# A change to a kernel

A Trainium2 kernel in raw Bass. Each change is traced through the code before it is run; then its result is given, and at the end why.

## The inputs

From the reference program:

~~~python
kernel_name = 'mk_prb_d1_jaxref_r4_476f96'
~~~

The reference program's inputs, by name, type and shape:

~~~text
L0_attn_u: float32 [1, 2048, 512]
L0_attn_in_proj_w: float32 [2320, 512]
L0_attn_conv_w: float32 [1280, 4]
L0_attn_conv_b: float32 [1280]
L0_attn_dt_bias: float32 [16]
L0_attn_A_log: float32 [16]
L0_attn_D_skip: float32 [16]
L0_attn_norm_w: float32 [1024]
L0_attn_out_proj_w: float32 [512, 1024]
L0_ffn_w_gate_router: float32 [8, 512]
L0_ffn_w_gate_proj: float32 [8, 192, 512]
L0_ffn_w_up_proj: float32 [8, 192, 512]
L0_ffn_w_down_proj: float32 [8, 512, 192]
~~~

## The kernel

This version passes the check below. Parts that the changes do not touch are left out, as marked.

~~~python
from contextlib import ExitStack
import concourse.bass as bass
from concourse import mybir
ALU = mybir.AluOpType
ACT = mybir.ActivationFunctionType
AX = mybir.AxisListType
F32 = mybir.dt.float32
F32R = mybir.dt.float32r
BF16 = mybir.dt.bfloat16
U32 = mybir.dt.uint32
I32 = mybir.dt.int32
P = 128
TOKENS, D = 2048, 512
KD = D // P
INNER, STATE, HEADS, HD, TAPS = 1024, 128, 16, 64, 4
XB = INNER // P
CB = XB + 2
E, F = 8, 192
FH = F // 2
T = TOKENS // P
G = T // 2
GT = 2 * P
C = HEADS + E
J = 2 * T + E - 1
# ... lines 25 to 29 left out
EPS = 1e-5
BIG = 1.0e30
class Area:
    def __init__(self, nc, start, end):
        self.nc, self.at, self.end = nc, start, end
    def __call__(self, name, shape, dt=F32):
        size = SIZES[dt]
        for n in shape[1:]:
            size *= n
        at, self.at = self.at, self.at + (size + 31) // 32 * 32
        assert self.at <= self.end, (name, self.at, self.end)
        return self.nc.alloc_sbuf_tensor_at(name, shape, dt, offset=at)
def block(nc, x, w_in, w_dtr, w_out, conv_w, conv_b, dt_bias, a_log, d_skip, norm_w,
          w_gu, w_down, ident_in, tri_in, stri_in, row_in, part_in, out):
    ctx = ExitStack()
    with ctx:
        def sem(name):
            return ctx.enter_context(nc.semaphore(name))
        def dram(name, shape):
            return nc.dram_tensor(name, shape, F32, kind="Internal").ap()
        xn_d = dram("xn_d", (TOKENS, D))
        xt_d = dram("xt_d", (G, P, KD, GT))
        cs_d = dram("cs_d", (T, HEADS, P))
        y_d = dram("y_d", (J * P, D))
        start = (nc.sbuf_base + 63) // 32 * 32
        top = nc.sbuf_usable_end // 32 * 32
        weights_size = E * (KD * 2 * F + 2 * D) * 2 * 4
        lasting = Area(nc, start, top)
        ident = lasting("ident", [P, P])
        tri = lasting("tri", [P, P])
        cs_tok = lasting("cs_tok", [P, T, HEADS])
        dt_tok = lasting("dt_tok", [P, T, HEADS])
        slot_u = lasting("slot_u", [P, 2, T], U32)
        prob = lasting("prob", [P, 2, T])
        idx = lasting("idx", [P, J], U32)
        eidx = lasting("eidx", [1, J], I32)
        packed = lasting("packed", [1, (J - 3) // 2], I32)
        wts = Area(nc, top - weights_size, top)
        guh = wts("guh", [P, E, KD, 2 * F], F32R)
        gul = wts("gul", [P, E, KD, 2 * F], F32R)
        dh = wts("dh", [FH, E, 2, D], F32R)
        dl = wts("dl", [FH, E, 2, D], F32R)
        gu_size, d_size = KD * 2 * F * 4, 2 * D * 4
        odd_stage = (Area(nc, top - weights_size + E * gu_size + (E - 1) * gu_size, top)("gur1", [P, KD, 2 * F]),
                     Area(nc, top - d_size, top)("dr1", [FH, 2, D]))
# ... lines 75 to 80 stand in the diff
                                w_gu, w_down, ident_in, tri_in, stri_in, row_in, part_in, xn_d, xt_d, cs_d,
# ... lines 82 to 95 stand in the diff
    body(0, 0, 0)
    with eng.Fori(0, (n - 1 - last) // 2) as i:
        body(i * 2 + 1, 1, i)
# ... lines 99 to 101 left out
class Chain:
    def __init__(self, eng, semaphore):
        self.eng, self.semaphore, self.n = eng, semaphore, 0
    def after(self):
        if self.n:
            self.eng.wait_ge(self.semaphore, self.n)
    def step(self, ins):
        ins.then_inc(self.semaphore, 1)
# ... lines 110 to 112 left out
def front(nc, area, sem, x, w_dtr_in, dt_bias, a_log, w_gu, w_down, ident_in, tri_in, stri_in, row_in, part_in,
          xn_d, xt_d, cs_d, ident, tri, cs_tok, dt_tok, slot_u, prob, idx, eidx, packed, guh, gul, dh, dl,
          odd_stage, front_done):
    with ExitStack() as ctx:
        sb = area
        def pb(name, shape):
            return ctx.enter_context(nc.psum_tensor(name, shape, F32))
# ... lines 120 to 133 left out
        over = Area(nc, area.at, area.end)
# ... lines 135 to 150 left out
        end = over("end", [P, E])
# ... lines 152 to 173 left out
        w_in = [sem(f"ew_in{i}") for i in range(2)]
        w_hi = sem("ew_hi")
        w_lo = sem("ew_lo")
# ... lines 177 to 209 left out
        def sync(sp):
            sp.dma_start(xin[0][:, :, :], xr[0]).then_inc(x_in[0], 16)
            sp.dma_start(ident[:, :], ident_in).then_inc(consts_in, 16)
            sp.dma_start(wr[:, :, :], w_dtr_in).then_inc(consts_in, 16)
            sp.dma_start(row[:, :], row_in.broadcast_to([P, ROW_N])).then_inc(consts_in, 16)
            sp.dma_start(bias_bc[:, :], dt_bias.broadcast_to([P, HEADS])).then_inc(consts_in, 16)
            sp.dma_start(alog_bc[:, :], a_log.broadcast_to([P, HEADS])).then_inc(consts_in, 16)
            sp.dma_start(tri[:, :], tri_in).then_inc(consts_in, 16)
            sp.dma_start(stri[:, :], stri_in).then_inc(consts_in, 16)
            sp.dma_start(part[:, :], part_in).then_inc(consts_in, 16)
            sp.dma_start(xin[1][:, :, :], xr[1]).then_inc(x_in[1], 16)
            def body(q, par):
                sp.wait_ge(xn_done, q + 1)
                sp.dma_start(xnr[q], xin[par][:, :, :]).then_inc(xn_out, 16)
                sp.wait_ge(xt_done, q * 2 + 2)
                sp.dma_start(xt_d[q], xt[par][:, :, :]).then_inc(xt_out[par], 16)
                if not static(q, NQ - 2, NQ - 1):
                    sp.wait_ge(xn_out, q * 16 + 16)
                    sp.dma_start(xin[par][:, :, :], xr[q + 2]).then_inc(x_in[par], 16)
            body(0, 0)
            body(1, 1)
            with sp.Fori(0, (NQ - 4) // 2) as i:
                body(i * 2 + 2, 0)
                body(i * 2 + 3, 1)
            body(NQ - 2, 0)
            body(NQ - 1, 1)
            for i in range(2):
                sp.wait_ge(xt_out[i], 16 * (NQ // 2) + i * 16)
            sp.wait_ge(xn_out, 16 * NQ)
            sp.sem_inc(rows_stored, 1)
            sp.wait_ge(ct_copied, 4)
            sp.dma_start(cs_d.rearrange("t h l -> h t l"), cst_rows[:, :, :]).then_inc(cs_out, 16)
            sp.wait_ge(cs_out, 16)
        def gpsimd(pool):
            pool.memset(nhalf[:, :], -0.5).then_inc(nh_done, 1)
            pool.wait_ge(nh_done, 1)
            for i in range(2):
                pool.dma_start(gur[i][:, :, :], w_gu[i]).then_inc(w_in[i], 16)
                pool.dma_start(dr[i][:, :, :], w_down[i]).then_inc(w_in[i], 16)
            def body(q, par, r):
                pool.wait_ge(mv_done, q + 1)
                pool.tensor_tensor(rstd[:, :], veps[:, :], nhalf[:, :], ALU.pow).then_inc(rstd_done, 1)
                if not static(q, 0, NQ - 1):
                    pool.wait_ge(w_lo, q * 2)
                    pool.dma_start(gur[1 - par][:, :, :], w_gu[q + 1]).then_inc(w_in[1 - par], 16)
                    pool.dma_start(dr[1 - par][:, :, :], w_down[q + 1]).then_inc(w_in[1 - par], 16)
            by_twos(pool, NQ, body)
        def scalar(act):
            act.wait_ge(consts_in, 16 * 8)
            act.activation(a_bc[:, :], alog_bc[:, :], ACT.Exp).then_inc(a_done, 1)
            def body(q, par, r):
                act.wait_ge(w_in[par], r * 32 + 32)
                act.copy(guh[:, bass.ds(q, 1), :, :].rearrange("p e k n -> p (e k) n"), gur[par][:, :, :]
                         ).then_inc(w_hi, 1)
                act.copy(dh[:, bass.ds(q, 1), :, :].rearrange("p e k n -> p (e k) n"), dr[par][:, :, :]
                         ).then_inc(w_hi, 1)
                if not static(q, 0):
                    act.wait_ge(r_done, q - 1 + CR)
                    act.wait_ge(xt_out[par], r * 16 + par * 16)
                for j in range(2):
                    act.wait_ge(tr_done, q * 2 + j + 1)
                    act.copy(xt[par][:, :, j * P:(j + 1) * P], pt[j][:, :, :]).then_inc(xt_done, 1)
            by_twos(act, NQ, body)
            act.wait_ge(b1, 1)
            act.activation(big[1][:, :, :], big[1][:, :, :], ACT.Exp).then_inc(e1, 1)
            act.wait_ge(b2, 1)
            act.activation(t1[2][:, :], t1[2][:, :], ACT.Exp).then_inc(e2, 1)
            act.wait_ge(cs_ready, 1)
            act.copy(cs_tok[:, :, :], pcs[:, :, :]).then_inc(cs_copied, 1)
            for k in range(4):
                act.wait_ge(ct_done, k + 1)
                act.copy(cst_rows[:, 4 * k:4 * k + 4, :], pct[:, :, :]).then_inc(ct_copied, 1)
        def vector(dve):
            dve.sem_inc(xt_out[1], 16)
            def statistics(q, par, r):
# ... lines 285 to 287 left out
                at = q * 6 + 2
                dve.wait_ge(st_chain, at)
                even, odd = stats[par][:, :, 1], stats[par][:, :, 4]
                dve.tensor_tensor(mv[:, :, 0], even, odd, ALU.add).then_inc(st_chain, 1)
                dve.tensor_tensor(mv[:, :, 1], even, odd, ALU.subtract).then_inc(st_chain, 1)
                dve.tensor_tensor(veps[:, :], stats[par][:, :, 2], stats[par][:, :, 5], ALU.add).then_inc(st_chain, 1)
                dve.wait_ge(st_chain, at + 3)
# ... lines 295 to 297 left out
                dve.tensor_scalar(veps[:, :], veps[:, :], 1.0 / D, EPS, ALU.mult, ALU.add).then_inc(st_chain, 1)
                dve.wait_ge(st_chain, at + 4)
                dve.tensor_tensor(veps[:, :], veps[:, :], mv[:, :, 1], ALU.add).then_inc(mv_done, 1)
# ... lines 301 to 305 left out
            def body(q, par, r):
                dve.wait_ge(rstd_done, q + 1)
                for j in range(2):
                    ins = dve.tensor_scalar(xin[par][:, j, :], xin[par][:, j, :], mv[:, j, 0:1], rstd[:, j:j + 1],
                                            ALU.subtract, ALU.mult)
                ins.then_inc(xn_done, 1)
# ... lines 312 to 314 left out
                dve.wait_ge(w_hi, q * 2 + 2)
                dve.tensor_tensor(gul[:, bass.ds(q, 1), :, :].rearrange("p e k n -> p (e k) n"), gur[par][:, :, :],
                                  guh[:, bass.ds(q, 1), :, :].rearrange("p e k n -> p (e k) n").bitcast(F32),
                                  ALU.subtract).then_inc(w_lo, 1)
                dve.tensor_tensor(dl[:, bass.ds(q, 1), :, :].rearrange("p e k n -> p (e k) n"), dr[par][:, :, :],
                                  dh[:, bass.ds(q, 1), :, :].rearrange("p e k n -> p (e k) n").bitcast(F32),
                                  ALU.subtract).then_inc(w_lo, 1)
# ... lines 322 to 327 left out
            dve.wait_ge(w_lo, 2 * E)
# ... lines 329 to 389 left out
            dve.tensor_tensor(m2[:, :], p2[:, :], m1[:, :], ALU.subtract).then_inc(b2, 1)
# ... lines 391 to 393 left out
            step, at = 1, 0
            for k in (9, 7, 5):
# ... lines 396 to 400 left out
                step, at = step * 2, 1 - at
# ... lines 402 to 405 left out
            dve.tensor_tensor(earlier[:, step + 1:, :], sums[at][:, step:T - 1, :], sums[at][:, 0:T - 1 - step, :],
                              ALU.add).then_inc(picks_done, 1)
# ... lines 408 to 464 left out
            low, high = slice(0, (J - 3) // 2), slice(1, (J - 1) // 2)
# ... lines 466 to 494 left out
        def tensor(pe):
            pe.wait_ge(consts_in, 16 * 8)
            pe.sem_inc(r_done, CR)
            def project(q, par):
# ... lines 499 to 508 left out
                pe.transpose(prt[:, 1, :], rt[:, P:2 * P], ident[0:C, 0:C]).then_inc(rtr_done, 1)
# ... lines 510 to 547 left out
def experts(nc, area, sem, w_in, win_stage, stage_in, xn_d, y_d, ident, idx, eidx, packed, guh, gul, dh, dl, front_done):
    with ExitStack() as ctx:
        sb = area
        def pb(name, shape):
            return ctx.enter_context(nc.psum_tensor(name, shape, F32))
# ... lines 553 to 568 left out
        xg_in = [sem(f"xg_in{i}") for i in range(2)]
# ... lines 570 to 581 left out
        y_out = [sem(f"y_out{i}") for i in range(2)]
        y_t = y_d.rearrange("(j p) d -> j p d", p=P)
        def sync(sp):
            sp.wait_ge(front_done, 1)
            def body(j, par, r):
                sp.wait_ge(y_done, j + 1 + CR)
                sp.dma_start(y_t[j], yo[par][:, :]).then_inc(y_out[par], 16)
                if static(j, 0):
# ... lines 590 to 597 stand in the diff
            pool.wait_ge(front_done, 1)
            def body(j, par, r):
                pool.wait_ge(xtr, j + CR - 1) if not static(j, 0) else None
                pool.tensor_copy(ic[par][:, :], idx[:, bass.ds(j, 1)]).then_inc(ic_done, 1)
                pool.wait_ge(ic_done, j + 1)
                pool.sem_inc(ic_ready, 1)
                pool.indirect_dma_start(xg[par][:, :], None, xn_d,
                                        bass.IndirectOffsetOnAxis(ap=ic[par][:, 0:1], axis=0)).then_inc(xg_in[par], 16)
            by_twos(pool, J, body, 2)
        def scalar(act):
            act.sem_inc(y_done, CR)
            def high(j, par):
                act.wait_ge(xtr, j + 1 + CR)
                act.copy(xgh[par][:, :, :], px[par][:, :, :]).then_inc(x_hi, 1)
            def result(j, par, r):
                act.wait_ge(down, j + 1 + CR)
                act.wait_ge(y_out[par], r * 16 + 16)
                act.copy(yo[par][:, :], pd[par][:, :]).then_inc(y_done, 1)
            def body(j, par, r):
                act.wait_ge(gu, j + 1)
                act.wait_ge(hg_done, j + CR)
                act.activation(th[:, :], pg[par][:, 0:F], ACT.Tanh, scale=0.5).then_inc(th_done, 1)
                if not static(j, J - 2, J - 1):
                    high(j + 2, par)
                if not static(j, 0):
                    result(j - 1, 1 - par, r - 1 + par)
                act.wait_ge(htr, j + 1)
                act.copy(hh[par][:, :, :], ph[par][:, :, :]).then_inc(h_hi, 1)
            high(0, 0)
            high(1, 1)
            by_twos(act, J, body, 2)
            result(J - 1, (J - 1) % 2, (J - 1) // 2)
        def vector(dve):
            dve.wait_ge(front.cs_out, 16)
            dve.sem_inc(front_done, 1)
            for s in (hg_done, x_lo):
                dve.sem_inc(s, CR)
            dve.sem_inc(h_lo, 2)
            dve.sem_inc(h_done, 2)
            for i in range(2):
                dve.sem_inc(y_out[i], 16)
            def low(j, par):
                dve.wait_ge(x_hi, j + 1)
                dve.tensor_tensor(xgl[par][:, :, :], px[par][:, :, :], xgh[par][:, :, :].bitcast(F32),
                                  ALU.subtract).then_inc(x_lo, 1)
            def body(j, par, r):
                dve.wait_ge(th_done, j + 1)
                dve.scalar_tensor_tensor(out=hg[:, :], in0=th[:, :], scalar=1.0, in1=pg[par][:, 0:F],
                                         op0=ALU.add, op1=ALU.mult).then_inc(hg_done, 1)
                dve.wait_ge(hg_done, j + 1 + CR)
                dve.wait_ge(htr, j) if not static(j, 0) else None
                dve.tensor_tensor(h[:, :], hg[:, :], pg[par][:, F:2 * F], ALU.mult).then_inc(h_done, 1)
                if not static(j, J - 2, J - 1):
                    low(j + 2, par)
                dve.wait_ge(h_hi, j + 1)
                dve.tensor_tensor(hl[par][:, :, :], ph[par][:, :, :], hh[par][:, :, :].bitcast(F32),
                                  ALU.subtract).then_inc(h_lo, 1)
            low(0, 0)
            low(1, 1)
            by_twos(dve, J, body, 2)
        def tensor(pe):
            pe.sem_inc(xtr, CR)
            pe.sem_inc(down, CR)
            pe.wait_ge(front_done, 1)
            def turn(j, par, r):
                pe.wait_ge(xg_in[par], r * 16 + 16)
# ... lines 664 to 695 left out
            def body(j, par, r):
# ... lines 697 to 702 left out
                elif par == 1:
                    both[:] = [pe.value_load(packed[0:1, bass.ds(r, 1)], min_val=0, max_val=E ** 4 - 1)]
                    before, following = both[0] & (E - 1), (both[0] >> 6) & (E - 1)
                else:
                    before, following = (both[0] >> 3) & (E - 1), (both[0] >> 9) & (E - 1)
# ... lines 708 to 714 left out
            both = []
            first = expert_of(0)
            turn(0, 0, 0)
            turn(1, 1, 0)
# ... lines 719 to 726 stand in the diff
    NP = len(PAIRS)
    assert NP == NX + NZ
    TAKEN = ((0, 1, 2, 3), (4, 5, 6, 7, 8))
    with ExitStack() as ctx:
# ... lines 731 to 739 stand in the diff
        y = over("y", [P, XB, P])
        ysq = over("ysq", [P, XB, P])
        xl1 = over("xl1", [P, KD, GT], F32R)
        wh = sb("wh", [P, KD, (CB + XB) * P], F32R)
        wl = sb("wl", [P, KD, (CB + XB) * P], F32R)
        wo = sb("wo", [P, XB, D])
        conv_w = sb("conv_w", [P, CB, TAPS])
        conv_b = sb("conv_b", [P, CB])
        d_skip = sb("d_skip", [P, XB])
        norm_w = sb("norm_w", [P, XB])
        ones = sb("ones", [P, 1])
# ... lines 751 to 758 stand in the diff
        e2 = sb("e2", [P, XB, P])
        cst = [sb(f"cst{i}", [P, HEADS]) for i in range(2)]
        dec = [sb(f"dec{i}", [P, HEADS]) for i in range(2)]
# ... lines 762 to 764 left out
        carry = sb("carry", [P, XB, 2, HD])
        var = sb("var", [P, 1])
        rstd = sb("rstdy", [P, 1])
        res = sb("res", [P, D])
        ya = [sb(f"ya{i}", [P, D]) for i in range(2)]
        pwt = sb("pwt", [P, 2])
        sidx = sb("sidx", [P, 2], U32)
        o = sb("o", [P, D])
        pi = [pb(f"pi{i}", [P, 2, GT]) for i in range(2)]
        pxb = [pb(f"pxb{i}", [P, 4, P]) for i in range(2)]
# ... lines 775 to 783 stand in the diff
        xg_in = [sem(f"xt_in{i}") for i in range(2)]
        xh_done = sem("xh_done")
        xl_done = sem("xl_done")
# ... lines 787 to 829 left out
        ss = sem("ss")
        var_done = sem("var_done")
        rstd_done = sem("rstd_done_m")
# ... lines 833 to 847 stand in the diff
            sp.dma_start(norm_w[:, :], norm_w_in).then_inc(c_in, 16)
            def load_x(g, par):
                sp.dma_start(xl[par][:, :, :].bitcast(F32), xt_d[g]).then_inc(xg_in[par], 16)
            def load_decays(t, c):
                sp.dma_start(m[c][:, :, :], cs_d[t].unsqueeze(0).broadcast_to([P, HEADS, P])).then_inc(bc_in[c], 16)
            def load_decays2(t):
                for half in range(2):
                    sp.dma_start(e2[half * HD:(half + 1) * HD, :, :],
                                 cs_d[t][half * XB:(half + 1) * XB, :].unsqueeze(0).broadcast_to([HD, XB, P])
                                 ).then_inc(e2_in, 16)
# ... lines 858 to 866 stand in the diff
                for c in range(2):
                    t = g * 2 + c
                    if not static(t, T - 1):
                        sp.wait_ge(ydiag, t * 2 + CR)
                        load_decays(t + 1, 1 - c)
                    if c == 0 and not static(g, G - 2, G - 1):
                        sp.wait_ge(in_full, g * NP + NP + CR)
                        load_x(g + 2, par)
                    elif c == 0 and static(g, G - 2):
                        sp.wait_ge(in_full, g * NP + NP + CR)
                        sp.sem_inc(xg_in[par], 16)
# ... lines 878 to 885 left out
                body(i * 2 + 2, 0)
                body(i * 2 + 3, 1)
            body(G - 2, 0)
# ... lines 889 to 901 stand in the diff
                pool.wait_ge(tree, t * 3 + 4)
                pool.tensor_tensor(ysq[:, 0:2, :], ysq[:, 0:2, :], ysq[:, 2:4, :], ALU.add).then_inc(tree, 1)
                pool.wait_ge(tree, t * 3 + 5)
                pool.tensor_tensor(ysq[:, 0:1, :], ysq[:, 0:1, :], ysq[:, 1:2, :], ALU.add).then_inc(tree, 1)
            def factor(t):
                pool.wait_ge(var_done, t + 1 + CR)
                pool.wait_ge(o_done, t + CR)
                pool.tensor_tensor(rstd[:, :], var[:, :], nhalf[:, :], ALU.pow).then_inc(rstd_done, 1)
            def body(g, par):
                for c in range(2):
# ... lines 912 to 916 left out
                    pool.tensor_tensor(xdd[:, :, :, :], xdt[:, :, :, :],
                                       dec[c][:, :].rearrange("p (a b) -> p b a", a=2).unsqueeze(3)
                                       .broadcast_to([P, XB, 2, HD]), ALU.mult).then_inc(xdd_done, 1)
# ... lines 920 to 926 left out
                    pool.sem_inc(sidx_ready, 1)
# ... lines 928 to 934 left out
                    pool.tensor_tensor(carry[:, :, :, :], carry[:, :, :, :],
                                       cd[c][:, :].rearrange("p (a b) -> p b a", a=2).unsqueeze(3)
                                       .broadcast_to([P, XB, 2, HD]), ALU.mult).then_inc(cdec, 1)
                    pool.wait_ge(yd, t * 2 + 2 + CR)
                    pool.wait_ge(ye, t * 2 + 2 + CR)
                    pool.tensor_tensor(y[:, :, :], y[:, :, :], e2[:, :, :], ALU.add).then_inc(yadd, 1)
# ... lines 941 to 947 left out
        def stage_act(act, g, n, par):
            convolved, i = PAIRS[n]
            act.wait_ge(in_full, g * NP + n + 1 + CR)
            if convolved:
                if i == 0:
                    act.wait_ge(ctap, g * (3 * CB) + CR)
                    act.copy(raw[:, :, 0:HALO], raw[:, :, GT:GT + HALO]).then_inc(halo, 1)
                    act.wait_ge(halo, g + 1)
                act.copy(raw[:, 2 * i:2 * i + 2, HALO:HALO + GT], pi[n % 2][:, :, :]).then_inc(inx_free, 1)
                act.wait_ge(inx_free, g * NX + i + 1 + CR)
                for b in (2 * i, 2 * i + 1):
                    act.activation(xs[par][:, b, :], raw[:, b, 0:GT], ACT.Identity, bias=conv_b[:, b:b + 1],
                                   scale=conv_w[:, b, 0:1]).then_inc(tap, 1)
# ... lines 961 to 963 left out
            convolved, i = PAIRS[n - 1]
            if n and convolved:
                act.wait_ge(ctap, g * (3 * CB) + 6 * i + 6 + CR)
# ... lines 967 to 969 left out
        def stage_dve(dve, g, n, par):
            convolved, i = PAIRS[n]
            if convolved:
                for k in range(1, TAPS):
                    for b in (2 * i, 2 * i + 1):
                        if k == 1:
                            dve.wait_ge(tap, g * CB + b + 1)
                        else:
                            dve.wait_ge(ctap, g * (3 * CB) + 6 * i + 2 * (k - 1) + (b - 2 * i) - 1 + CR)
                        dve.scalar_tensor_tensor(out=xs[par][:, b, :], in0=raw[:, b, k:k + GT],
                                                 scalar=conv_w[:, b, k:k + 1], in1=xs[par][:, b, :],
                                                 op0=ALU.mult, op1=ALU.add).then_inc(ctap, 1)
            else:
                dve.wait_ge(tz_done, g * NZ + i + 1)
                zz = zs[par][:, 2 * i:2 * i + 2, :]
                dve.scalar_tensor_tensor(out=zz, in0=zz, scalar=1.0, in1=pi[n % 2][:, :, :],
                                         op0=ALU.add, op1=ALU.mult).then_inc(inz_free, 1)
            convolved, i = PAIRS[n - 1]
# ... lines 988 to 992 left out
        def split_act(act, g, par, r):
            act.wait_ge(xg_in[par], r * 16 + 16)
            act.copy(xh[par][:, :, :], xl[par][:, :, :].bitcast(F32)).then_inc(xh_done, 1)
        def split_dve(dve, g, par):
            dve.wait_ge(xh_done, g + 1)
            dve.tensor_tensor(xl[par][:, :, :], xl[par][:, :, :].bitcast(F32), xh[par][:, :, :].bitcast(F32),
                              ALU.subtract).then_inc(xl_done, 1)
        def stage_pe(pe, g, n, par):
            convolved, i = PAIRS[n]
            if n == 0:
                pe.wait_ge(xl_done, g + 1)
            if n >= 2:
                conv2, i2 = PAIRS[n - 2]
# ... lines 1006 to 1008 left out
            for h in range(2):
                at = (2 * i + h + (0 if convolved else CB)) * P
                k3 = 0
                for ww, xx in ((wh, xh[par]), (wl, xh[par]), (wh, xl[par])):
                    for k in range(KD):
# ... lines 1014 to 1028 stand in the diff
                    act.wait_ge(cdec, t - 1 + CR)
                act.activation(dec[c][:, :], dec[c][:, :], ACT.Exp)
                act.activation(cd[c][:, :], m[c][:, :, P - 1], ACT.Exp).then_inc(dec_done, 1)
                act.wait_ge(dec_done, t + 1 + CR)
            def kernel_part(t, c, part, parts):
                for h in range(HEADS * part // parts, HEADS * (part + 1) // parts):
                    act.activation(m[c][:, h, :], m[c][:, h, :], ACT.Relu, bias=cst[c][:, h:h + 1],
                                   scale=-1.0).then_inc(seg, 1)
                if part == parts - 1:
                    act.wait_ge(seg, t * HEADS + HEADS)
                    act.activation(m[c][:, :, :], m[c][:, :, :], ACT.Exp, scale=-1.0).then_inc(me, 1)
            def square(t):
                act.wait_ge(ygate, t + 1 + CR)
                act.wait_ge(ss, t + CR)
# ... lines 1043 to 1053 stand in the diff
                    taken = TAKEN[c] if not static(g, G - 1) else ()
                    more = not static(t, T - 1)
                    act.wait_ge(btr, t + 1)
                    act.wait_ge(st, t + CR)
                    act.copy(btok[:, :], pk[:, 0, :]).then_inc(btok_done, 1)
# ... lines 1059 to 1062 left out
                    if more:
                        decay_factors(t + 1, 1 - c)
                        kernel_part(t + 1, 1 - c, 0, 4)
# ... lines 1066 to 1069 left out
                    if more:
                        kernel_part(t + 1, 1 - c, 1, 4)
                        kernel_part(t + 1, 1 - c, 2, 4)
                    for n in taken[2:3]:
                        stage_act(act, g + 1, n, 1 - par)
                    if more:
                        kernel_part(t + 1, 1 - c, 3, 4)
                    if c == 1 and taken:
                        split_act(act, g + 2, par, r + 1)
                    for n in taken[3:]:
# ... lines 1080 to 1099 stand in the diff
                if not static(t, 0):
                    dve.wait_ge(me, t - 1 + CR)
                    dve.wait_ge(xdd_done, t - 1 + CR)
                dve.tensor_copy(cst[c][:, :], cs_tok[:, bass.ds(t, 1), :].rearrange("p t h -> p (t h)")
                                ).then_inc(cst_done, 1)
                dve.wait_ge(cst_done, t + 1)
# ... lines 1106 to 1118 stand in the diff
                    tok = slice(c * P, (c + 1) * P)
                    first = static(t, 0)
                    taken = TAKEN[c] if not static(g, G - 1) else ()
                    def decayed(half):
                        blocks = slice(4 * half, 4 * half + 4)
# ... lines 1124 to 1126 left out
                    def own(half):
# ... lines 1128 to 1131 left out
                        for b in range(4 * half, 4 * half + 4):
                            ins = dve.scalar_tensor_tensor(
                                out=y[:, b, :], in0=xs[par][:, b, tok], scalar=d_skip[:, b:b + 1],
                                in1=py[1][:, b - 4 * half, :], op0=ALU.mult, op1=ALU.add)
                        ins.then_inc(yd, 1)
# ... lines 1137 to 1146 left out
                    dve.tensor_tensor(cbm[:, :], pk[:, 1, :], tri[:, :], ALU.mult).then_inc(cbm_done, 1)
                    dve.wait_ge(me, t + 1 + CR)
                    dve.wait_ge(cbm_done, t + 1 + CR)
                    dve.tensor_tensor(m[c][:, :, :], m[c][:, :, :],
                                      cbm[:, :].unsqueeze(1).broadcast_to([P, HEADS, P]), ALU.mult).then_inc(m_done, 1)
# ... lines 1152 to 1170 left out
                    for half in range(2):
                        dve.wait_ge(st, t + 1 + CR)
                        sl = carry[:, 4 * half:4 * half + 4, :, :].rearrange("p b a d -> p (b a d)")
                        dve.tensor_tensor(sl, pxb[half][:, :, :].rearrange("p b l -> p (b l)"), sl,
                                          ALU.add).then_inc(cadd, 1)
# ... lines 1176 to 1179 left out
            def residual(t):
                if not static(t, 0):
                    dve.wait_ge(res_done, t + CR)
                dve.tensor_copy(pwt[:, :], prob[:, :, bass.ds(t, 1)].rearrange("p k t -> p (k t)")
# ... lines 1184 to 1187 left out
                dve.scalar_tensor_tensor(out=res[:, :], in0=ya[0][:, :], scalar=pwt[:, 0:1], in1=res[:, :],
                                         op0=ALU.mult, op1=ALU.add).then_inc(ra_done, 1)
                dve.wait_ge(ra_done, t + 1)
                dve.wait_ge(ya_in[1], t * 16 + 16)
                dve.scalar_tensor_tensor(out=res[:, :], in0=ya[1][:, :], scalar=pwt[:, 1:2], in1=res[:, :],
# ... lines 1193 to 1199 stand in the diff
                dve.wait_ge(res_done, t + 1 + CR)
                dve.wait_ge(o_out, t * 16 + 16)
                dve.scalar_tensor_tensor(out=o[:, :], in0=po[:, :], scalar=rstd[:, 0:1], in1=res[:, :],
                                         op0=ALU.mult, op1=ALU.add).then_inc(o_done, 1)
            groups(dve, body)
# ... lines 1205 to 1218 stand in the diff
                for b in range(XB):
                    mm = pe.matmul(po[:, :], y[:, b, :], wo[:, b, :], start=b == 0, stop=b == XB - 1)
                mm.then_inc(op, 1)
# ... lines 1222 to 1224 left out
                pe.matmul(pk[:, 2, 0:1], ysq[:, 0, :], ones[:, :], start=True, stop=True).then_inc(ss, 1)
            def body(g, par):
                for c in range(2):
                    t = g * 2 + c
                    tok = slice(c * P, (c + 1) * P)
                    taken = TAKEN[c] if not static(g, G - 1) else ()
                    def stage(n):
                        for k in taken[n:n + 1]:
                            stage_pe(pe, g + 1, k, 1 - par)
                    def off(half):
                        pe.wait_ge(ye, t * 2 + half + CR)
                        for b in range(4):
                            cols = carry[:, 4 * half + b, :, :].rearrange("p a d -> p (a d)")
                            mm = pe.matmul(py[0][:, b, :], cols, xs[par][:, XB + 1, tok], start=True, stop=True)
# ... lines 1239 to 1247 left out
                    if not static(t, 0, 1):
                        pe.wait_ge(var_done, t - 1 + CR)
                    pe.wait_ge(cbm_done, t + CR)
                    pe.transpose(pk[:, 0, :], xs[par][:, XB, tok], ident[:, :]).then_inc(btr, 1)
                    pe.wait_ge(cadd, t * 2 + CR)
                    for half in range(2):
                        for b in range(4):
                            tr = pe.transpose(pxb[half][:, b, :], xs[par][:, 4 * half + b, tok], ident[:, :])
                        tr.then_inc(xtr, 1)
                    stage(0)
                    pe.wait_ge(btok_done, t + 1 + CR)
                    pe.matmul(pk[:, 1, :], xs[par][:, XB, tok], xs[par][:, XB + 1, tok], start=True,
                              stop=True).then_inc(cbt, 1)
                    stage(1)
# ... lines 1262 to 1264 left out
                    stage(2)
# ... lines 1266 to 1273 left out
                    mm.then_inc(st, 1)
                    diag(1)
                    stage(3)
# ... lines 1277 to 1282 stand in the diff
    from concourse.bass_utils import run_bass_kernel_spmd as run
    a = {k: np.ascontiguousarray(v) for k, v in inputs.items()}
    w = a["L0_attn_in_proj_w"]
    zw, xw, dtw = w[:INNER], w[INNER:INNER + CB * P], w[INNER + CB * P:]
    def by_half(v):
        return v.reshape(XB, 2, -1).transpose(1, 0, 2).reshape(v.shape)
# ... lines 1289 to 1298 left out
    arrays = {
        "x": a["L0_attn_u"].reshape(TOKENS, D),
        "w_in": rows(np.concatenate([xw, zw]).T, KD),
        "w_dtr": rows(np.concatenate([by_half(dtw), a["L0_ffn_w_gate_router"]]).T, KD),
        "w_out": rows(a["L0_attn_out_proj_w"].T, XB),
# ... lines 1304 to 1324 left out
~~~

## The check

Each version is built for the chip and then run in the instruction-level simulator with its race detector on. The run must end, and the outputs must be finite and agree with the reference within bounds. A version can fail by a data race, a semaphore race, a deadlock, NaN or inf, wrong values, a read of memory that it has not written, or a refusal by the build. The simulator fills memory that was never written with NaN and refuses most reads of bytes that still belong to an earlier tile.

## Change 1, to the kernel above

~~~diff
--- before.py
+++ after.py
@@ -75,6 +75,7 @@
         win_stage = Area(nc, lasting.at, top)("win_stage", [P, KD - 1, (CB + XB) * P])
         slice_size = (CB + XB) * P * 4
         stage_in = sem("stage_in")
+        ended = {name: sem(f"ended_{name}") for name in ("gpsimd", "scalar", "vector", "tensor")}
         front_done = sem("front_done")
         with nc.Block() as engines:
             front_parts = front(nc, Area(nc, lasting.at, top - weights_size), sem, x, w_dtr, dt_bias, a_log,
@@ -82,14 +83,18 @@
                                 ident, tri, cs_tok, dt_tok, slot_u, prob, idx, eidx, packed, guh, gul, dh, dl, odd_stage, front_done)
             expert_parts = experts(nc, Area(nc, lasting.at + PRE * slice_size, top - weights_size), sem, w_in, win_stage, stage_in,
                                    xn_d, y_d, ident, idx, eidx, packed, guh, gul, dh, dl, front_done)
+            mamba_parts = mamba(nc, Area(nc, lasting.at, top), lasting.at, stage_in, ended, experts.y_out, sem, x,
+                                w_in, w_out, conv_w, conv_b, d_skip, norm_w, xt_d, cs_d, y_d, ident, tri, cs_tok,
+                                dt_tok, slot_u, prob, out)
             for name in ("sync", "gpsimd", "scalar", "vector", "tensor"):
-                def both(eng, name=name):
+                def stages(eng, name=name):
                     front_parts[name](eng)
                     expert_parts[name](eng)
+                    if name != "sync":
+                        eng.sem_inc(ended[name], 1)
+                    mamba_parts[name](eng)
                 {"sync": engines.sync, "gpsimd": engines.gpsimd, "scalar": engines.scalar,
-                 "vector": engines.vector, "tensor": engines.tensor}[name](both)
-        mamba(nc, Area(nc, lasting.at + (KD - 1) * slice_size, top), lasting.at, win_stage, stage_in, sem, x, w_in, w_out, conv_w, conv_b, d_skip,
-              norm_w, xt_d, cs_d, y_d, ident, tri, cs_tok, dt_tok, slot_u, prob, out)
+                 "vector": engines.vector, "tensor": engines.tensor}[name](stages)
 PRE = 2
 CR = 1
 def by_twos(eng, n, body, last=1):
@@ -590,8 +595,6 @@
                     for k in range(PRE):
                         sp.dma_start(win_stage[:, k, :], w_in[:, k, :]).then_inc(stage_in, 16)
             by_twos(sp, J, body, 2)
-            for i in range(2):
-                sp.wait_ge(y_out[i], 16 * ((J + 1 - i) // 2) + 16)
         def gpsimd(pool):
             pool.wait_ge(front.rows_stored, 1)
             pool.wait_ge(front.idx_done, 1)
@@ -719,8 +722,9 @@
             gate_up(0, 0, first)
             by_twos(pe, J, body, 2)
             down_product(J - 1, (J - 1) % 2, expert_of(J - 1))
+        experts.y_out = y_out
         return {"sync": sync, "gpsimd": gpsimd, "scalar": scalar, "vector": vector, "tensor": tensor}
-def mamba(nc, area, stage_at, win_stage, stage_in, sem, x, w_in, w_out_in, conv_w_in, conv_b_in, d_skip_in, norm_w_in,
+def mamba(nc, area, stage_at, stage_in, ended, y_out, sem, x, w_in, w_out_in, conv_w_in, conv_b_in, d_skip_in, norm_w_in,
           xt_d, cs_d, y_d, ident, tri, cs_tok, dt_tok, slot_u, prob, out):
     NX, NZ = CB // 2, XB // 2
     PAIRS = ((True, 0), (True, 1), (True, 2), (False, 0), (True, 3), (True, 4), (False, 1), (False, 2), (False, 3))
@@ -731,9 +735,12 @@
         sb = area
         def pb(name, shape):
             return ctx.enter_context(nc.psum_tensor(name, shape, F32))
-        wlast = sb("wlast", [P, (CB + XB) * P])
-        wraw = [win_stage[:, k, :] for k in range(KD - 1)] + [wlast[:, :]]
-        over = Area(nc, stage_at, sb.at)
+        stage = Area(nc, stage_at, sb.end)
+        wraw = stage("wraw", [P, KD, (CB + XB) * P])
+        HALO = TAPS - 1
+        raw = stage("raw", [P, CB, HALO + GT])
+        sb.at = stage.at
+        over = Area(nc, stage_at, stage_at + (CB + XB) * P * KD * 4)
         m = [over(f"m{i}", [P, HEADS, P]) for i in range(2)]
         xdt = over("xdt", [P, XB, 2, HD])
         xdd = over("xdd", [P, XB, 2, HD])
@@ -751,8 +758,6 @@
         nhalf = sb("nhalf1", [P, 1])
         xh = [sb(f"xh{i}", [P, KD, GT], F32R) for i in range(2)]
         xl = [sb("xl0", [P, KD, GT], F32R), xl1]
-        HALO = TAPS - 1
-        raw = sb("raw", [P, CB, HALO + GT])
         xs = [sb(f"xs{i}", [P, CB, GT]) for i in range(2)]
         zs = [sb(f"zs{i}", [P, XB, GT]) for i in range(2)]
         tx = [sb(f"tx{i}", [P, 2, GT]) for i in range(2)]
@@ -775,9 +780,10 @@
         py = [pb(f"py{i}", [P, 4, P]) for i in range(2)]
         pk = pb("pk", [P, 4, P])
         po = pb("po", [P, D])
-        w_in_s = [sem(f"w_in_s{k}") for k in range(PRE, KD)]
+        w_in_s = [sem(f"w_in_s{k}") for k in range(2)]
         w_hi = sem("w_hi")
-        w_lo = sem("w_lo")
+        w_lo = [sem("w_lo0"), sem("w_lo1")]
+        wo_done = sem("wo_done")
         c_in = sem("c_in")
         prep = sem("prep")
         nh_done = sem("nh_done_m")
@@ -833,15 +839,26 @@
         res_done = sem("res_done")
         o_done = sem("o_done")
         o_out = sem("o_out")
-        block = ctx.enter_context(nc.Block())
+        FIRST = 6 * P
         out_t = out.rearrange("(t p) d -> t p d", p=P)
         x_t = x.rearrange("(t p) d -> t p d", p=P)
+        OWN = 2
+        def columns(n):
+            convolved, i = PAIRS[n]
+            at = (2 * i + (0 if convolved else CB)) * P
+            return slice(at, at + 2 * P)
+        def split_weights(eng, n, done):
+            eng.wait_ge(w_hi, n + 1)
+            eng.tensor_tensor(wl[:, :, columns(n)], wraw[:, :, columns(n)], wh[:, :, columns(n)].bitcast(F32),
+                              ALU.subtract).then_inc(done, 1)
         def groups(eng, body):
             by_twos(eng, G, lambda g, par, r: body(g, par))
-        @block.sync
-        def _(sp):
-            for k in range(PRE, KD):
-                sp.dma_start(wraw[k], w_in[:, k, :]).then_inc(w_in_s[k - PRE], 16)
+        def sync(sp):
+            for name in ("tensor", "scalar", "vector", "gpsimd"):
+                sp.wait_ge(ended[name], 1)
+            sp.dma_start(xl[0][:, :, :].bitcast(F32), xt_d[0]).then_inc(xg_in[0], 16)
+            for n, cols in enumerate((slice(0, FIRST), slice(FIRST, (CB + XB) * P))):
+                sp.dma_start(wraw[:, PRE:, cols], w_in[:, PRE:, cols]).then_inc(w_in_s[n], 16)
             sp.dma_start(conv_w[:, :, :], conv_w_in).then_inc(c_in, 16)
             sp.dma_start(conv_b[:, :], conv_b_in).then_inc(c_in, 16)
             sp.dma_start(d_skip[:, :], d_skip_in).then_inc(c_in, 16)
@@ -858,9 +875,9 @@
             def store(t):
                 sp.wait_ge(o_done, t + 1 + CR)
                 sp.dma_start(out_t[t], o[:, :]).then_inc(o_out, 16)
-            load_x(0, 0)
             sp.dma_start(wo[:, :, :], w_out_in).then_inc(c_in, 16)
-            sp.wait_ge(w_lo, KD)
+            sp.wait_ge(w_lo[0], OWN)
+            sp.wait_ge(w_lo[1], NP - OWN)
             load_decays(0, 0)
             load_x(1, 1)
             def body(g, par):
@@ -889,13 +906,21 @@
             body(G - 1, 1)
             store(T - 1)
             sp.wait_ge(o_out, 16 * T + 16)
-        @block.gpsimd
-        def _(pool):
+        def gpsimd(pool):
             for s in (yadd, ygate, xdd_done, cdec, rstd_done):
                 pool.sem_inc(s, CR)
             pool.sem_inc(tree, 3)
+            for name in ("tensor", "scalar", "vector"):
+                pool.wait_ge(ended[name], 1)
             pool.memset(nhalf[:, :], -0.5).then_inc(nh_done, 1)
             pool.wait_ge(nh_done, 1)
+            for n in range(OWN, NP):
+                split_weights(pool, n, w_lo[1])
+            pool.wait_ge(c_in, 80)
+            pool.tensor_tensor(wo[:, :, :], wo[:, :, :], norm_w[:, :].unsqueeze(2).broadcast_to([P, XB, D]),
+                               ALU.mult).then_inc(wo_done, 1)
+            for i in range(2):
+                pool.wait_ge(y_out[i], 16 * ((J + 1 - i) // 2) + 16)
             def sums(t):
                 pool.wait_ge(ysqd, t + 1 + CR)
                 pool.tensor_tensor(ysq[:, 0:4, :], ysq[:, 0:4, :], ysq[:, 4:8, :], ALU.add).then_inc(tree, 1)
@@ -1014,15 +1039,19 @@
                         mm = pe.matmul(pi[n % 2][:, h, :], ww[:, k, at:at + P], xx[:, k, :], start=k3 == 0, stop=k3 == 11)
                         k3 += 1
             mm.then_inc(in_full, 1)
-        @block.scalar
-        def _(act):
+        def scalar(act):
             for s in (inx_free, btok_done, dec_done, me, e2_done, ysqd):
                 act.sem_inc(s, CR)
-            for k in range(KD):
-                act.wait_ge(stage_in, 16 * PRE) if k < PRE else act.wait_ge(w_in_s[k - PRE], 16)
-                act.copy(wh[:, k, :], wraw[k]).then_inc(w_hi, 1)
+            for name in ("tensor", "vector", "gpsimd"):
+                act.wait_ge(ended[name], 1)
+            act.wait_ge(stage_in, 16 * PRE)
+            def high(n):
+                act.wait_ge(w_in_s[0 if columns(n).stop <= FIRST else 1], 16)
+                act.copy(wh[:, :, columns(n)], wraw[:, :, columns(n)]).then_inc(w_hi, 1)
             split_act(act, 0, 0, 0)
-            act.wait_ge(prep, 4)
+            for n in range(3):
+                high(n)
+            act.wait_ge(prep, 5)
             def decay_factors(t, c):
                 act.wait_ge(dsub, t + 1)
                 if not static(t, 0):
@@ -1043,11 +1072,15 @@
                 act.activation(ysq[:, :, :], y[:, :, :], ACT.Square).then_inc(ysqd, 1)
             for n in range(NP):
                 stage_act(act, 0, n, 0)
-                if n == 3:
+                if n + 3 < NP:
+                    high(n + 3)
+                if n == 6:
+                    decay_factors(0, 0)
+                if n == 7:
+                    kernel_part(0, 0, 0, 2)
                     split_act(act, 1, 1, 0)
-                    decay_factors(0, 0)
-                if n > 3:
-                    kernel_part(0, 0, n - 4, NP - 4)
+                if n == 8:
+                    kernel_part(0, 0, 1, 2)
             def body(g, par, r):
                 for c in range(2):
                     t = g * 2 + c
@@ -1080,20 +1113,22 @@
                         stage_act(act, g + 1, n, 1 - par)
             by_twos(act, G, body)
             square(T - 1)
-        @block.vector
-        def _(dve):
+        def vector(dve):
             for s in (inz_free, xs_done, xdt_done, cbm_done, m_done, ye, yd, cadd, var_done, o_done, ctap, res_done):
                 dve.sem_inc(s, CR)
             dve.sem_inc(o_out, 16)
+            for name in ("tensor", "scalar", "gpsimd"):
+                dve.wait_ge(ended[name], 1)
+            split_dve(dve, 0, 0)
+            for n in range(OWN):
+                split_weights(dve, n, w_lo[0])
             dve.memset(ones[:, :], 1.0).then_inc(prep, 1)
             dve.memset(carry[:, :, :, :], 0.0).then_inc(prep, 1)
-            for k in range(KD):
-                dve.wait_ge(w_hi, k + 1)
-                dve.tensor_tensor(wl[:, k, :], wraw[k], wh[:, k, :].bitcast(F32), ALU.subtract).then_inc(w_lo, 1)
-            split_dve(dve, 0, 0)
+            for i in range(2):
+                dve.wait_ge(y_out[i], 16 * ((J + 1 - i) // 2) + 16)
             dve.memset(raw[:, :, GT:GT + HALO], 0.0).then_inc(prep, 1)
             dve.wait_ge(c_in, 80)
-            dve.tensor_scalar(conv_w[:, :, :], conv_w[:, :, :], 0.5, None, ALU.mult)
+            dve.tensor_scalar(conv_w[:, :, :], conv_w[:, :, :], 0.5, None, ALU.mult).then_inc(prep, 1)
             dve.tensor_scalar(conv_b[:, :], conv_b[:, :], 0.5, None, ALU.mult).then_inc(prep, 1)
             def decay_differences(t, g, c):
                 dve.wait_ge(bc_in[c], g * 16 + 16)
@@ -1106,13 +1141,9 @@
                 dve.tensor_tensor(dec[c][:, :], m[c][:, :, P - 1], cst[c][:, :], ALU.subtract).then_inc(dsub, 1)
             for n in range(NP):
                 stage_dve(dve, 0, n, 0)
-                if n == 1:
+                if n == 6:
                     decay_differences(0, 0, 0)
-                if n == 4:
-                    split_dve(dve, 1, 1)
-            for b in range(XB):
-                ins = dve.tensor_scalar(wo[:, b, :], wo[:, b, :], norm_w[:, b:b + 1], 0.5, ALU.mult, ALU.mult)
-            ins.then_inc(prep, 1)
+            split_dve(dve, 1, 1)
             def body(g, par):
                 for c in range(2):
                     t = g * 2 + c
@@ -1193,7 +1224,7 @@
                                          op0=ALU.mult, op1=ALU.add).then_inc(res_done, 1)
             def variance(t):
                 dve.wait_ge(ss, t + 1 + CR)
-                dve.tensor_scalar(var[:, :], pk[:, 2, 0:1], 0.25 / INNER, EPS, ALU.mult, ALU.add).then_inc(var_done, 1)
+                dve.tensor_scalar(var[:, :], pk[:, 2, 0:1], 1.0 / INNER, 4 * EPS, ALU.mult, ALU.add).then_inc(var_done, 1)
             def finish(t):
                 dve.wait_ge(rstd_done, t + 1 + CR)
                 dve.wait_ge(op, t + 1 + CR)
@@ -1205,14 +1236,16 @@
             residual(T - 1)
             variance(T - 1)
             finish(T - 1)
-        @block.tensor
-        def _(pe):
+        def tensor(pe):
             for s in (in_full, st, yoff, ydiag, op, ss):
                 pe.sem_inc(s, CR)
-            pe.wait_ge(w_lo, KD)
+            for name in ("scalar", "vector"):
+                pe.wait_ge(ended[name], 1)
             for n in range(NP):
+                pe.wait_ge(w_lo[0], n + 1) if n < OWN else pe.wait_ge(w_lo[1], n + 1 - OWN)
                 stage_pe(pe, 0, n, 0)
             pe.wait_ge(prep, 5)
+            pe.wait_ge(wo_done, 1)
             def project(t):
                 pe.wait_ge(ygate, t + 1 + CR)
                 pe.wait_ge(o_done, t + CR)
@@ -1277,6 +1310,7 @@
                     stage(4)
             groups(pe, body)
             project(T - 1)
+        return {"sync": sync, "gpsimd": gpsimd, "scalar": scalar, "vector": vector, "tensor": tensor}
 def kernel(**inputs):
     import numpy as np
     import concourse.bacc as bacc
~~~

### Trace

1. The diff in order, without judgement.
 - `block`: four `ended` semaphores; mamba becomes a third part in the same Block; `ended[name]` is incremented between experts and mamba; mamba's area starts at `lasting.at`.
 - experts: the `y_out` waits leave the end of sync; `experts.y_out` is exported.
 - mamba memory: `wraw` is one [P,4,2304] tensor, `raw` follows it, and `over` lies on `wraw`.
 - Semaphores: `w_in_s` per column part, `w_lo` per engine, `wo_done`.
 - sync: waits all `ended`, loads `xl[0]`, two `wraw` DMAs, waits both `w_lo`.
 - gpsimd: splits n=2..8, scales `wo`, waits `y_out`.
 - scalar: `high(n)` by column pair, `prep` 5, moved decay pieces.
 - vector: splits n=0,1, moved waits, `conv_w` now increments `prep`.
 - variance constants; tensor waits per stage and on `wo_done`.

2. Memory. One slice is 18·128·4 = 9216 bytes, so `wraw` is 36864. `over` holds two `m` (16384), then xdt, xdd, y, ysq and xl1 at 4096 each (20480): 36864 exactly, the assert's limit. The old form had three staged slices plus `wlast`, also 36864, and `raw` (10·259·4 = 10360, padded 10368) only moved. The total does not grow. Slices 0 and 1 of `wraw` have the same bytes and layout as `win_stage[:, k, :]`, which experts sync filled.

3. Who writes `wraw` before its reads? Slices 0 and 1 are covered by `act.wait_ge(stage_in, 16 * PRE)`. Slices 2 and 3 arrive in two DMAs, each with its own semaphore. Pairs 0, 1, 2 end at columns 256, 512, 768; `FIRST` = 768, so they take `w_in_s[0]`. Pair 3 is (False, 0), columns 1280 to 1536, on `w_in_s[1]`; pairs 4 to 8 also end beyond 768. Vector and gpsimd read after `eng.wait_ge(w_hi, n + 1)`, which carries the DMA order through scalar. Closed.

4. Can `over` be written while `wraw` is read? Sync waits `w_lo[0]` 2 and `w_lo[1]` 7, all nine splits, before `load_decays(0, 0)` and `load_x(1, 1)`. Each split follows its `w_hi` copy. First writes of xdt, y and ysq come after vector passed `bc_in[0]`, itself after those waits. Closed. The split of `w_lo` also means each semaphore has one incrementing engine, so a wait for n+1 names one particular instruction.

5. Does `ended` prove completion? `eng.sem_inc(ended[name], 1)` stands alone, and the Trainium skill (PSUM page) warns that a sequencer-only increment can fire with an engine instruction in flight. So each in-flight tail is tested. Tensor's last down product: scalar passed `act.wait_ge(down, j + 1 + CR)` for j=38 before its own `ended`, so every weight read is over when gpsimd, waiting `ended["scalar"]`, writes `nhalf` or `wl`. Vector's last `hl` write precedes that down product. Scalar's last `yo` copy: sync passed `y_done` 40 for its store before loading. Tensor's first write to `pi[0]` waits `w_lo[0]` 1, which follows a scalar `wh` copy, and that queue is strict FIFO after the `pd` read. Tensor does not wait `ended["gpsimd"]`, but gpsimd cannot touch PSUM and the `wl` reads wait `w_lo[1]`. Closed.

6. Removed `y_out` waits. Is `yo` still being read by the last stores when its bytes are overwritten? Sync writes offsets 18432 to 36864 without waiting. Vector waits `y_out` (20·16+16 and 19·16+16, for 20 even and 19 odd stores out of J = 39) before the `raw` memset; scalar writes `raw` only after `prep` 5. So these waits make `yo` under `raw` (36864 to 47232) safe; they do not cover `yo` under slices 2 and 3. The allocation lines of experts are left out. Sizes implied by use: xg, xgh, xgl 12288; th, hg, h 2304; hh, hl 4096; together 18688, above the 18432 bytes of the two slices. A `yo` declared last would sit under `raw`; the placement itself stays unprinted. `y_d` reads in gpsimd follow its own `y_out` waits, which are the same counts.

7. Does anything above `raw` meet `yo`? Weights take 163840; with about 208 KiB usable they start near 49152, while `lasting` takes roughly 3.8 KB, so `wh` starts near 51000. The experts area ends before it.

8. Deadlock. Scalar: `split_act`, `high` 0..2, then `prep` 5. Vector: `split_dve` needs `xh_done` 1, splits need `w_hi` 1 and 2, then two memsets, the `y_out` waits, raw, `c_in` 80, conv_w, conv_b: five increments. The five `c_in` DMAs (conv_w, conv_b, d_skip, norm_w, wo) come before sync's `w_lo` waits. Middle trip: tensor stage 3 needs `w_hi` 4, from `high(3)` after `stage_act(0)`. Last: `high(8)` follows `stage_act(5)`, which needs vector only up to pair 4. Vector blocks at n=6 on `bc_in[0]`, which needs `w_hi` 9, already reachable. Scalar's `decay_factors(0, 0)` comes after its stage 6, and vector's stage 6 needs nothing of scalar's after that stage. `split_act(act, 1, 1, 0)` needs `load_x(1, 1)`, issued by then; `split_dve(dve, 1, 1)` follows vector's loop, and nothing in the prologue waits `xl_done` 2. Kernel parts 0 and 1 of 2 cover heads 0..7 and 8..15, making `seg` 16. No cycle.

9. Same-engine hazards. `conv_w` is scaled and later read by vector; the first read waits `tap`, from scalar after `prep` 5, and `conv_w` now increments `prep`. The `raw` halo memset is in the same count. Good.

10. `wo`: gpsimd waits `c_in` 80, multiplies SBUF by SBUF, increments `wo_done`; tensor waits it before the projections. The tensor_tensor subtract into F32R `wl` on gpsimd has SBUF operands with equal [P,4,256] shapes; the Trainium skill names no rule against it.

11. Values. Formerly weight factor 0.5 with (0.25·s/INNER + EPS)^-0.5. Now (s/INNER + 4·EPS)^-0.5 = 0.5·(0.25·s/INNER + EPS)^-0.5, with the 0.5 gone from `wo`. Equal.

12. PSUM and names: mamba's PSUM tensors are allocated after experts' context exits, reusing banks, and step 5 orders their first use. The net increase is seven semaphores; the total cannot be formed from the printed lines.

13. Weighing. No certain fault was met. The riskiest access is sync's DMA into `wraw[:, PRE:, cols]` with the last `yo` stores in flight. Vector's `y_out` wait ahead of `raw` does not hold back that DMA; it covers `yo` if `yo` is under `raw`, and the sizes fit that. A pass is the forecast, with a data race as the remaining alternative.

Verdict before the run: it passes the check (chance of passing: 80 in 100).

### Result

The version read memory that it had not written, or went out of bounds.

~~~text
RuntimeError: Attempt to read data for sbuf tensor wraw_145 (id: 101) accessed memory that's potentially conflicting with
  - win_stage_64 (line 41, 
~~~

## Trying a fix

The message says that a read through `wraw_145` meets bytes that the simulator still counts as those of `win_stage_64`; the rest is cut after "line 41,". Experts' sync fills slices 0 and 1 with `win_stage[:, k, :]`. Change 1 then allocates a second tensor, `wraw`, at the same `lasting.at`, and its DMAs write only `wraw[:, PRE:, cols]`. The first `high(0)` copies `wraw[:, :, columns(n)]`, all four slices, so slices 0 and 1 are read under a name that never wrote them. Step 2 compared layout and missed ownership. The line at fault is `wraw = stage("wraw", ...)`. One tensor for both writers and all readers would repair this. Widening `win_stage` to `KD` slices keeps the early fill, the column copies and the two-part load.

~~~diff
--- before.py
+++ after.py
@@ -73,5 +73,5 @@
         odd_stage = (Area(nc, top - weights_size + E * gu_size + (E - 1) * gu_size, top)("gur1", [P, KD, 2 * F]),
                      Area(nc, top - d_size, top)("dr1", [FH, 2, D]))
-        win_stage = Area(nc, lasting.at, top)("win_stage", [P, KD - 1, (CB + XB) * P])
+        win_stage = Area(nc, lasting.at, top)("win_stage", [P, KD, (CB + XB) * P])
         slice_size = (CB + XB) * P * 4
         stage_in = sem("stage_in")
@@ -84,5 +84,5 @@
             expert_parts = experts(nc, Area(nc, lasting.at + PRE * slice_size, top - weights_size), sem, w_in, win_stage, stage_in,
                                    xn_d, y_d, ident, idx, eidx, packed, guh, gul, dh, dl, front_done)
-            mamba_parts = mamba(nc, Area(nc, lasting.at, top), lasting.at, stage_in, ended, experts.y_out, sem, x,
+            mamba_parts = mamba(nc, Area(nc, lasting.at, top), lasting.at, win_stage, stage_in, ended, experts.y_out, sem, x,
                                 w_in, w_out, conv_w, conv_b, d_skip, norm_w, xt_d, cs_d, y_d, ident, tri, cs_tok,
                                 dt_tok, slot_u, prob, out)
@@ -725,5 +725,5 @@
         experts.y_out = y_out
         return {"sync": sync, "gpsimd": gpsimd, "scalar": scalar, "vector": vector, "tensor": tensor}
-def mamba(nc, area, stage_at, stage_in, ended, y_out, sem, x, w_in, w_out_in, conv_w_in, conv_b_in, d_skip_in, norm_w_in,
+def mamba(nc, area, stage_at, win_stage, stage_in, ended, y_out, sem, x, w_in, w_out_in, conv_w_in, conv_b_in, d_skip_in, norm_w_in,
           xt_d, cs_d, y_d, ident, tri, cs_tok, dt_tok, slot_u, prob, out):
     NX, NZ = CB // 2, XB // 2
@@ -736,6 +736,6 @@
         def pb(name, shape):
             return ctx.enter_context(nc.psum_tensor(name, shape, F32))
-        stage = Area(nc, stage_at, sb.end)
-        wraw = stage("wraw", [P, KD, (CB + XB) * P])
+        wraw = win_stage
+        stage = Area(nc, stage_at + (CB + XB) * P * KD * 4, sb.end)
         HALO = TAPS - 1
         raw = stage("raw", [P, CB, HALO + GT])
~~~

All four slices are now written and read as `win_stage`, so no read crosses names. The tensor spans 36864 bytes from `lasting.at`, exactly the old `wraw`, and `raw` keeps its address; the space total is unchanged. Waits and counts are untouched. Experts' tiles are still overlaid in slices 2 and 3, written only after the `ended` waits. The left risk is a hidden race: the last `yo` stores against those DMAs, or a bare `ended` increment. Chance of passing: 77 in 100.

The patched version passed the check.

The run confirms that one tensor name over all four slices satisfies the ownership check; it does not separate the hunks, and the patched version was not run on a chip. Addresses, instructions and waits stay as they were, so the patch quiets the check while the program does the same as before. It gives up nothing of the change: the column-wise split and the single Block remain.

## Why change 1 failed

The rule is the checker's: it refuses most reads of bytes that still belong to an earlier tile, this copy's among them. The kernel before the change took `win_stage[:, k, :]` for k up to 2 and gave only slice 3 its own `wlast`, so each slice was read under the name that wrote it.

A chip would not be harmed by this. Both tensors start at `lasting.at` with a slice pitch of 9216 bytes, and `act.wait_ge(stage_in, 16 * PRE)` waits for both staging DMAs. A DMA's full increment means that its data has landed, as the Trainium skill's DMA page states. The repair therefore satisfies the ownership check and does not mend the data.

The trace in hindsight. Step 2 stopped short. It saw the overlap and accepted it on a sentence that is true but speaks of layout only: "Slices 0 and 1 of `wraw` have the same bytes and layout as `win_stage[:, k, :]`, which experts sync filled." Step 3, headed "Who writes `wraw` before its reads?", then closed the same read on the `stage_in` wait, and that "Closed" is false under the stated check. That wait gives order but does not make the bytes belong to `wraw`.

The evidence was printed. The removed line `wraw = [win_stage[:, k, :] for k in range(KD - 1)] + [wlast[:, :]]` kept the writer's name, the added line made a new tensor, and the stated check refuses most reads of another tile's bytes.

Step 12 also miscounts. The additions are four `ended`, one more `w_lo` and `wo_done`, a net six semaphores rather than seven; `w_in_s` stays at two. Step 13 forecast a pass, kept a data race as the remaining alternative and ranked the `yo` overlap as the riskiest access; the run ended in a refused read instead. That overlap is not what the message reports, and the patched version passes with the same `y_out` waits.

To carry over. When a change declares a tensor over bytes that another tensor covers, check for every read that those bytes were last written under the name that is read. A semaphore wait and an identical layout do not satisfy this simulator's ownership check.
